# A change to a kernel

A Trainium2 kernel in Tile. Each change is traced through the code before it is run; then its result is given, and at the end why.

## The inputs

From the reference program:

~~~python
kernel_name = 'mk_macaron_d2_jaxref_r8_f7df9a'
~~~

The reference program's inputs, by name, type and shape:

~~~text
L0_attn_x: float32 [2, 1024, 256]
L0_attn_ln1_g: float32 [256]
L0_attn_ln1_b: float32 [256]
L0_attn_ln2_g: float32 [256]
L0_attn_ln2_b: float32 [256]
L0_attn_tm_decay: float32 [256]
L0_attn_tm_first: float32 [256]
L0_attn_tm_mk: float32 [1, 1, 256]
L0_attn_tm_mv: float32 [1, 1, 256]
L0_attn_tm_mr: float32 [1, 1, 256]
L0_attn_Wk: float32 [256, 256]
L0_attn_Wv: float32 [256, 256]
L0_attn_Wr: float32 [256, 256]
L0_attn_Wo: float32 [256, 256]
L0_attn_cm_mk: float32 [1, 1, 256]
L0_attn_cm_mr: float32 [1, 1, 256]
L0_attn_Wkey: float32 [1024, 256]
L0_attn_Wval: float32 [256, 1024]
L0_attn_Wcr: float32 [256, 256]
L0_ffn_gate_w: float32 [256, 8]
L0_ffn_w_gate: float32 [8, 256, 176]
L0_ffn_w_up: float32 [8, 256, 176]
L0_ffn_w_down: float32 [8, 176, 256]
L0_ffn_sw_gate: float32 [256, 352]
L0_ffn_sw_up: float32 [256, 352]
L0_ffn_sw_down: float32 [352, 256]
L1_attn_W_in: float32 [768, 256]
L1_attn_b_in: float32 [768]
L1_attn_W_out: float32 [256, 256]
L1_attn_b_out: float32 [256]
L1_ffn_gate_w: float32 [256, 32]
L1_ffn_wg: float32 [32, 256, 96]
L1_ffn_wu: float32 [32, 256, 96]
L1_ffn_wd: float32 [32, 96, 256]
L1_ffn_sg: float32 [256, 192]
L1_ffn_su: float32 [256, 192]
L1_ffn_sd: float32 [192, 256]
~~~

## The kernel

This version passes the check below. Parts that the changes do not touch are left out, as marked.

~~~python
from contextlib import ExitStack, contextmanager
import concourse.bass as bass
import concourse.tile as tile
from concourse import mybir
from concourse._compat import with_exitstack
from concourse.masks import make_identity, make_upper_triangular
F32 = mybir.dt.float32
I32 = mybir.dt.int32
AF = mybir.ActivationFunctionType
ALU = mybir.AluOpType
AX = mybir.AxisListType
P = 128
D = 256
DC = D // P
BATCH, SEQ = 2, 1024
NTOK = BATCH * SEQ
NT = NTOK // P
BT = 4
TB = BT * P
NB = NTOK // TB
TPB = SEQ // P
EPS = 1e-5
ROT = D // 2
FF = 4 * D
MOE = {
# ... lines 26 to 28 left out
def moe_blocks(m, tiles=NT):
    return (tiles * P * m["K"] + m["E"] * (P - 1)) // P
SURE = {"L0": moe_blocks(MOE["L0"]), "L1": 68}
ENGINES = (
# ... lines 33 to 38 left out
def macaron_kernel(ctx: ExitStack, tc: tile.TileContext, a: dict, out: bass.AP):
    nc = tc.nc
    ctx.enter_context(tc.block(schedule_with_timeline_sim=True))
    const = ctx.enter_context(tc.tile_pool(name="const", bufs=1))
    xpool = ctx.enter_context(tc.tile_pool(name="x", bufs=1))
    work = ctx.enter_context(tc.tile_pool(name="work", bufs=2))
    small = ctx.enter_context(tc.tile_pool(name="small", bufs=2))
    back = ctx.enter_context(tc.tile_pool(name="back", bufs=2))
    psum = ctx.enter_context(
        tc.tile_pool(name="psum", bufs=2, space=bass.MemoryType.PSUM)
    )
    def bank(tag, name):
        return psum.tile([P, TB], F32, tag=tag, name=name)
    ident = const.tile([P, P], F32, name="ident")
    make_identity(nc, ident)
    eps = const.tile([P, 1], F32, name="eps")
    nc.gpsimd.memset(eps, EPS)
    ones = const.tile([P, 1], F32, name="ones")
    nc.gpsimd.memset(ones, 1.0)
    SYNC = mybir.DependencyInfo(mybir.DependencyClass.Sync, mybir.DependencyReason.DATA)
    row128 = const.tile([P, P], F32, name="row128")
    with tc.tile_pool(name="numbers", bufs=1) as pool:
        numbers = pool.tile([P, P], I32, name="numbers")
# ... lines 62 to 64 left out
    before = const.tile([P, P], F32, name="before")
    make_upper_triangular(nc, before, 1.0, diag=False)
    every = const.tile([P, P], F32, name="every")
    nc.gpsimd.memset(every, 1.0)
    before128 = const.tile([P, 32], F32, name="before128")
    nc.vector.tensor_scalar(before128, before[:, 0:32], float(P), None, ALU.mult)
    upto128 = const.tile([P, 32], F32, name="upto128")
# ... lines 72 to 74 left out
    behind128 = const.tile([P, 32], F32, name="behind128")
    nc.vector.tensor_scalar(behind128, upto128, -1.0, float(P), ALU.mult, ALU.add)
    own128 = const.tile([P, 32], F32, name="own128")
    nc.vector.tensor_scalar(own128, ident[:, 0:32], float(P), None, ALU.mult)
    others128 = const.tile([P, 32], F32, name="others128")
    nc.vector.tensor_scalar(others128, own128, -1.0, float(P), ALU.mult, ALU.add)
    x = []
    for t in range(NT):
        xt = xpool.tile([P, D], F32, name=f"x{t}")
        x.append(xt)
    def load_x(b):
        for t in range(BT * b, BT * b + BT):
            nc.sync.dma_start(out=x[t], in_=a["x"][t * P : (t + 1) * P, :])
    def load_square(pool, name):
        rows, cols = a[name].shape
        w = pool.tile([P, rows // P, cols], F32, name=f"w_{name}")
        nc.sync.dma_start(out=w, in_=a[name].rearrange("(c p) o -> p c o", p=P))
        return w
    def statistics(src, n, name):
        mv = small.tile([P, n, 2], F32, tag="mv", name=f"mv_{name}", bufs=4)
        for i in range(n):
            st = small.tile([P, 6], F32, tag="st", name=f"st_{name}_{i}", bufs=4)
            nc.vector.bn_stats(st, src[i])
            nc.vector.bn_aggr(mv[:, i, :], st)
        rstd = small.tile([P, n], F32, tag="rstd", name=f"rstd_{name}", bufs=4)
        nc.scalar.activation(rstd, mv[:, :, 1], AF.Sqrt, bias=eps)
        nc.vector.reciprocal(rstd, rstd)
        shift = small.tile([P, n], F32, tag="shift", name=f"shift_{name}", bufs=4)
        nc.vector.scalar_tensor_tensor(shift, mv[:, :, 0], -1.0, rstd, ALU.mult, ALU.mult)
        return rstd, shift
    def normalize(src, dst, n, name):
        rstd, shift = statistics(src, n, name)
        for i in range(n):
            if i % 2:
                nc.scalar.activation(
                    dst[i], src[i], AF.Identity, bias=shift[:, i : i + 1], scale=rstd[:, i : i + 1]
                )
            else:
                nc.vector.tensor_scalar(
                    dst[i], src[i], rstd[:, i : i + 1], shift[:, i : i + 1], ALU.mult, ALU.add
                )
        return rstd, shift
    def transposed(src, c, name):
        pt = bank("pt", f"pt_{name}_{c}")
        for i in range(BT):
            nc.tensor.transpose(
                pt[:, i * P : (i + 1) * P], src[i][:, c * P : (c + 1) * P], ident
            )
        return pt
    def quad(pool, tag, name, bufs=None):
        t = pool.tile([P, BT, D], F32, tag=tag, name=name, bufs=bufs)
        return [t[:, i, :] for i in range(BT)]
    def route(w, lg, name, taken=None, comb=None):
        E, K = w["E"], w["K"]
        S = E + 8 - K
        s = small.tile([P, BT, S], F32, tag="s", name=f"s_{name}")
        nc.vector.memset(s, -1.0)
        sc = s[:, :, 0:E]
        if K == 2:
            mx = small.tile([P, BT], F32, tag="mx", name=f"mx_{name}")
# ... lines 135 to 139 left out
            tot = small.tile([P, BT], F32, tag="tot", name=f"tot_{name}")
# ... lines 141 to 144 left out
            )
        else:
            nc.scalar.activation(sc, lg, AF.Sigmoid)
        m8 = small.tile([P, BT, 8], F32, tag="m8", name=f"m8_{name}")
# ... lines 149 to 151 left out
        rest = small.tile([P, BT, S], F32, tag="rest", name=f"rest_{name}")
        for i in range(BT):
            nc.vector.match_replace(rest[:, i, :], m8[:, i, :], s[:, i, :], -2.0)
        if taken is None:
            taken = small.tile([P, BT, E], F32, tag="taken", name=f"taken_{name}")
        nc.vector.tensor_scalar(taken, rest[:, :, 0:E], -1.5, None, ALU.is_lt)
        if comb is None:
            comb = small.tile([P, BT, E], F32, tag="comb", name=f"comb_{name}")
# ... lines 160 to 162 left out
        else:
            tot = small.tile([P, BT], F32, tag="tot", name=f"tot_{name}")
# ... lines 165 to 171 left out
    def sparse_tiles(pool, layer):
        m = MOE[layer]
        E, H = m["E"], m["H"]
        C = -(-H // P)
        HP = H // C
        SH = 2 * H
        SU = -(-4 * H // TB)
        SC = -(-SH // P)
        rows = [(r, min(P, SH - r)) for r in range(0, SH, P)] if SH % P > 64 else [
            (k * (SH // SC), SH // SC) for k in range(SC)
        ]
        return dict(
            m,
            C=C,
            HP=HP,
            SH=SH,
            SU=SU,
            rows=rows,
            gu=pool.tile([P, DC, E, 2, H], F32, name=f"{layer}gu"),
            sgu=pool.tile([P, DC, SU, 2, SH // SU], F32, name=f"{layer}sgu"),
            sdown=pool.tile([P, SC, D], F32, name=f"{layer}sdown"),
            router=pool.tile([P, DC, E], F32, name=f"{layer}router"),
        )
    def load_sparse(w, layer, down_pool, pieces, after_first=None):
# ... lines 196 to 198 left out
        SH, SU, H, E = w["SH"], w["SU"], w["H"], w["E"]
        if down_pool is not None:
            w["down"] = down_pool.tile([w["HP"], E, w["C"], D], F32, name=f"{layer}down")
# ... lines 202 to 209 left out
        for k, (r, m) in enumerate(w["rows"]):
            nc.sync.dma_start(
                out=w["sdown"][0:m, k, :], in_=a[f"{layer}_down"][r : r + m, :]
            )
        if after_first is not None:
            after_first()
        step = E // pieces
        for lo in range(0, E, step):
            cols = slice(SH + lo * H, SH + (lo + step) * H)
            for z, k in enumerate(("gate", "up")):
                for c in range(DC):
# ... lines 221 to 225 left out
                    )
            if down_pool is not None:
                load_down(w, layer, lo, step)
    def load_down(w, layer, lo, n):
        cols = slice(w["SH"] + lo * w["H"], w["SH"] + (lo + n) * w["H"])
        nc.sync.dma_start(
            out=w["down"][:, lo : lo + n, :, :],
            in_=a[f"{layer}_down"][cols, :].rearrange(
                "(e c p) d -> p e c d", c=w["C"], p=w["HP"]
            ),
        )
    def fill_slots(xs, n, behind=None):
        zero = const.tile([P, D], F32, tag="zero", name=f"zero_{n}")
        nc.gpsimd.memset(zero, 0.0)
        d = nc.sync.dma_start(
            out=xs.rearrange("(n p) d -> p n d", p=P),
            in_=zero.unsqueeze(1).to_broadcast([P, n, D]),
        )
        if behind is not None:
            tc.add_manual_dep(d.ins, behind.name, SYNC, reason="not beside the blocks' loads")
    BLOCK = {"L0": 2.45, "L1": 1.41}
    SHARED = {"L0": 4.0, "L1": 4.8}
    CALL = 1.27
    still = const.tile([P, 96], F32, name="still")
    class Clock:
        now = pool = 0.0
        last = None
        block = {}
        threads = []
        calls = 0
        def called(self, d):
            self.last = d.ins
            self.pool = max(self.pool, self.now) + CALL
            self.calls += 1
            if self.calls % 3 == 0:
                for _ in range(5):
                    with tc.issue_after(self.last):
                        self.last = nc.gpsimd.memset(still, 0.0).ins
        def call(self, rank):
            yield self.pool + 0.01 * rank
            while self.pool > self.now:
                yield self.pool + 0.01 * rank
        def forget(self):
            self.last = None
            self.block.clear()
        def did(self, **kinds):
            for k, d in kinds.items():
                self.block[k] = d.ins
        def run(self, us):
            self.end = self.now + us
            while True:
                t = min(self.threads, default=None, key=lambda t: (t[0], t[1]))
                if t is None or t[0] > self.end:
                    break
                self.now = max(self.now, t[0])
                try:
                    t[0] = next(t[2])
                except StopIteration:
                    self.threads.remove(t)
            self.now = self.end
        def spent(self, us, gap):
            self.end += us
            return self.now + gap
        def begin(self, rank, thread):
            self.threads.append([self.now, rank, thread])
    clock = Clock()
    @contextmanager
    def in_turn():
        if clock.last is None:
            yield
        else:
            with tc.issue_after(clock.last):
                yield
    @contextmanager
    def behind_blocks():
        with ExitStack() as st:
            for d in clock.block.values():
                st.enter_context(tc.issue_after(d))
            yield
    HT = NT // 2
    QK = 3
    WHO = 4
    XB = 5
    def sparse_moe(layer, w, name, x, xs, ys, moe, given=None, out=None, bufs=2):
        E, K, H, C, HP = (w[k] for k in ("E", "K", "H", "C", "HP"))
        SH, SU, rows = w["SH"], w["SU"], w["rows"]
        NT = len(x)
        NB = NT // BT
        NBLK, sure = moe_blocks(w, NT), SURE[layer]
        first = [moe_blocks(w, BT * (g + 1)) for g in range(NB)]
        taken = moe.tile([P, NT, E], F32, tag="taken", name=f"taken_{name}", bufs=bufs)
        comb = moe.tile([P, NT, E], F32, tag="comb", name=f"comb_{name}", bufs=bufs)
        slot = moe.tile([P, NT, E], F32, tag="slot", name=f"slot_{name}", bufs=bufs)
        top = back.tile([P, NT, 8], F32, tag="top", name=f"top_{name}", bufs=2)
        idx = back.tile([P, NT, K], I32, tag="idx", name=f"idx_{name}", bufs=3)
        wk = back.tile([P, NT, K], F32, tag="wk", name=f"wk_{name}", bufs=2)
        who = moe.tile([1, P], I32, tag="who", name=f"who_{name}", bufs=bufs)
        used = moe.tile([1, 1], I32, tag="used", name=f"used_{name}", bufs=bufs)
        xn, xT = {}, {}
        if given is not None:
            xn[0], xT[0] = given
        scattered, stored, groups = [], [], []
        home = {"pool": moe}
        def places(t):
            h, i = divmod(t, HT)
            if h not in xn:
                pool = home["pool"]
                xn[h] = pool.tile([P, HT, D], F32, tag="xn", name=f"xn_{name}_{h}", bufs=2)
                xT[h] = pool.tile([P, DC, SEQ], F32, tag="xT", name=f"xTs_{name}_{h}", bufs=2)
            return xn[h], xT[h], i
        sent = {}
        def features_of(b, xb, xbT, o, sub):
            normalize(x[BT * b : BT * b + BT], xb, BT, sub)
            for c in range(DC):
                nc.scalar.copy(xbT[:, c, o * P : o * P + TB], transposed(xb, c, sub))
# ... lines 341 to 358 left out
        def plan(g):
# ... lines 360 to 366 left out
            count = small.tile([E, 1], F32, tag="count", name=f"count_{sub}", bufs=2)
            if g == 0:
                nc.vector.tensor_copy(count, pc[0:E, 0:1])
            else:
                nc.vector.tensor_tensor(count, pc[0:E, 0:1], groups[-1]["count"], ALU.add)
            over = small.tile([E, hi], F32, tag="over", name=f"over_{sub}")
            nc.vector.tensor_scalar(over, steps128[0:E, 0:hi], count, None, ALU.is_lt)
            cum = small.tile([E, 1], F32, tag="cum", name=f"cum_{sub}", bufs=5)
            nc.vector.tensor_reduce(cum, over, AX.X, ALU.add)
            own = cum
            if g > 0:
                own = small.tile([E, 1], F32, tag="own", name=f"own_{sub}", bufs=2)
                nc.vector.tensor_tensor(own, cum, groups[-1]["cum"], ALU.subtract)
            pr = bank("py", f"rank_{sub}")[:, 0 : BT * E].rearrange("p (t e) -> p t e", e=E)
            nc.tensor.matmul(pr, before, taken[:, lo:hi, :], start=True, stop=False)
            for t in range(BT - 1):
                nc.tensor.matmul(
                    pr[:, t + 1 : BT, :],
                    every,
                    taken[:, lo + t : lo + t + 1, :].to_broadcast([P, BT - 1 - t, E]),
                    start=False,
                    stop=False,
                )
            more, by = (own, before128) if g == 0 else (groups[-1]["count"], ident)
            nc.tensor.matmul(
                pr,
                more.to_broadcast([E, P]),
                by[0:E, 0:E].unsqueeze(1).to_broadcast([E, BT, E]),
                start=False,
                stop=True,
            )
            pb = bank("pt", f"far_{sub}")
            sums = [((own, before128),)]
            if g > 0:
                past = groups[-1]["cum"]
                sums = [((past, others128), (own, before128)), ((past, own128),), ((own, ident),)]
            for z, terms in enumerate(sums):
                for k, (v, m) in enumerate(terms):
                    nc.tensor.matmul(
# ... lines 406 to 408 left out
                        start=(k == 0),
                        stop=(k == len(terms) - 1),
                    )
            far = small.tile([P, 3, E], F32, tag="far", name=f"far_{sub}", bufs=2)
            n = len(sums)
            nc.vector.tensor_copy(
                far[:, 0:n, :], pb[:, 0 : n * E].rearrange("p (z e) -> p z e", e=E)
            )
            sl, tk = slot[:, lo:hi, :], taken[:, lo:hi, :]
            if g == 0:
                open_ = far[:, 0, :]
                nc.vector.scalar_tensor_tensor(sl, pr, 1.0, tk, ALU.add, ALU.mult)
            else:
                def wide(v):
                    return v.unsqueeze(1).to_broadcast([P, BT, E])
                was = groups[-1]["open"]
                step = small.tile([P, 2, E], F32, tag="step", name=f"step_{sub}", bufs=2)
                nc.vector.tensor_tensor(step[:, 0, :], far[:, 0, :], was, ALU.subtract)
# ... lines 427 to 430 left out
                nc.vector.tensor_tensor(sl, sl, tk, ALU.mult)
                open_ = step[:, 1, :]
                if g < NB - 1:
                    nc.vector.scalar_tensor_tensor(
                        open_, far[:, 2, :], 0.5, step[:, 0, :], ALU.is_gt, ALU.mult
                    )
                    nc.vector.tensor_tensor(open_, open_, was, ALU.add)
            for t in range(lo, hi):
                nc.vector.max(top[:, t, :], slot[:, t, :])
            nc.vector.tensor_scalar(idx[:, lo:hi, :], top[:, lo:hi, 0:K], -1.0, None, ALU.add)
            groups.append(dict(count=count, cum=cum, open=open_))
        def scatter(g, rank=0):
            for t in range(BT * g, BT * g + BT):
                for k in range(K):
                    yield from clock.call(rank)
                    with in_turn():
                        d = nc.gpsimd.indirect_dma_start(
                            out=xs,
                            out_offset=bass.IndirectOffsetOnAxis(
# ... lines 450 to 455 left out
                    tc.declare_no_dep(
                        d.ins, group=f"slots_{name}", reason="a slot is one pair's"
                    )
                    tc.add_to_no_dep_group(f"slots_{name}", d.ins)
                    scattered.append(d.ins)
        def owners():
            pc = bank("pt", f"ends_{name}")
            for g in range(NB):
                terms = [(upto128, groups[g]["cum"])]
                if g > 0:
                    terms.append((behind128, groups[g - 1]["cum"]))
                for k, (m, v) in enumerate(terms):
                    nc.tensor.matmul(
# ... lines 469 to 478 left out
            ends = small.tile([E, NB], F32, tag="ends", name=f"ends_{name}")
            nc.vector.tensor_copy(ends, pc[0:E, 0:NB])
            passed = small.tile([E, NB, P], F32, tag="passed", name=f"passed_{name}", bufs=1)
# ... lines 482 to 490 left out
            whole = small.tile([1, P], F32, tag="whole", name=f"whole_{name}", bufs=1)
# ... lines 492 to 498 left out
        def weights(h):
            ts = slice(HT * h, HT * h + HT)
            for k in range(K):
                same = moe.tile(
                    [P, HT, E], F32, tag="same", name=f"same_{name}_{h}_{k}", bufs=1
                )
                nc.vector.tensor_tensor(
                    same,
                    slot[:, ts, :],
                    top[:, ts, k : k + 1].to_broadcast([P, HT, E]),
                    ALU.is_equal,
                )
# ... lines 511 to 513 left out
        def part_of(t):
            parts[t] += 1
            if out is not None and parts[t] == 2:
                nc.sync.dma_start(out=out[t * P : (t + 1) * P, :], in_=x[t])
        def gates(dst, pg, width, sub):
            g = work.tile([P, width], F32, tag="g", name=f"g_{sub}", bufs=4)
            nc.scalar.activation(g, pg[:, 0:width], AF.Silu)
            nc.vector.tensor_tensor(dst, g, pg[:, width : 2 * width], ALU.mult)
        def shared_hidden(t):
            h = work.tile([P, SH], F32, tag="h", name=f"h_{name}_{t}")
            _, xbT, i = places(t)
            W = SH // SU
            for u in range(SU):
                pg = bank("pa" if u % 2 == 0 else "pb", f"pg_{name}_{t}_{u}")[:, 0 : 2 * W]
                for c in range(DC):
                    nc.tensor.matmul(
# ... lines 530 to 537 left out
        def turn(h, pieces, sub):
            pt = bank("pt", f"ph_{sub}")
            n = len(pieces)
            hT = work.tile([P, n, P], F32, tag="hT", name=f"hT_{sub}", bufs=3)
            for k, (r, m) in enumerate(pieces):
                nc.tensor.transpose(pt[0:m, k * P : (k + 1) * P], h[:, r : r + m], ident)
            lo = 0
            while lo < n:
                hi = lo
                while hi < n and pieces[hi][1] == pieces[lo][1]:
                    hi += 1
                m = pieces[lo][1]
# ... lines 550 to 553 left out
            return hT
        def shared(t0, t1):
            hs, hTs = {}, {}
            for q in range(t0, t1 + 2):
                if q < t1:
                    hs[q] = shared_hidden(q)
                if t0 <= q - 1 < t1:
                    hTs[q - 1] = turn(hs.pop(q - 1), rows, f"{name}_{q - 1}")
                if q >= t0 + 2:
                    t = q - 2
                    hT = hTs.pop(t)
                    py = bank("py", f"py_{name}_{t}")[:, 0:D]
                    for k, (r, m) in enumerate(rows):
                        nc.tensor.matmul(
# ... lines 568 to 570 left out
                            start=(k == 0),
                            stop=(k == len(rows) - 1),
                        )
                    nc.vector.scalar_tensor_tensor(x[t], py, 0.5, x[t], ALU.mult, ALU.add)
# ... lines 575 to 578 left out
        def fetch(b):
            xb = home["pool"].tile([P, D], F32, tag="xb", name=f"xb_{name}_{b}", bufs=XB)
            d = nc.sync.dma_start(out=xb, in_=xs[b * P : (b + 1) * P, :])
            for s in scattered:
                tc.add_manual_dep(d.ins, s.name, SYNC, reason="all tokens are at their slots")
            xbs[b] = xb
        def features(b):
            xb = xbs.pop(b)
            px = bank("pb", f"px_{name}_{b}")
            for c in range(DC):
                nc.tensor.transpose(
                    px[:, c * P : (c + 1) * P], xb[:, c * P : (c + 1) * P], ident
                )
            xbT = home["pool"].tile([P, DC, P], F32, tag="xbT", name=f"xbT_{name}_{b}", bufs=2)
            nc.scalar.copy(xbT.rearrange("p c t -> p (c t)"), px[:, 0 : DC * P])
            xbTs[b] = xbT
        def look_up(b):
            n = min(WHO, (sure if b < sure else NBLK) - b)
            regs = [nc.tensor.alloc_register(f"who_{name}_{b + i}") for i in range(n)]
            nc.tensor.load(regs, who[0:1, b : b + n])
            for i in range(n):
                ws[b + i] = nc.tensor.snap(regs[i], donate=True, min_val=0, max_val=E - 1)
        def inner(b):
            if b in (0, sure):
                look_up(b)
            xbT = xbTs.pop(b)
            e = ws[b]
            pg = bank("pa", f"pg_{name}_b{b}")[:, 0 : 2 * H]
            for c in range(DC):
# ... lines 608 to 613 left out
                )
            if (b + 1) % WHO == 0 and b + 1 < NBLK and b + 1 != sure:
                look_up(b + 1)
            h = work.tile([P, SH], F32, tag="h", name=f"h_{name}_b{b}")[:, 0:H]
            gates(h, pg, H, f"{name}_b{b}")
            bh[b] = h
        def outward(b):
            hT, e = bhT.pop(b), ws.pop(b)
            py = bank("py", f"py_{name}_b{b}")[:, 0:D]
            for k in range(C):
# ... lines 624 to 630 left out
            yb = home["pool"].tile([P, D], F32, tag="yb", name=f"yb_{name}_{b}", bufs=3)
            clock.did(vector=nc.vector.tensor_copy(yb, py), tensor=mm)
            d = nc.sync.dma_start(out=ys[b * P : (b + 1) * P, :], in_=yb)
            stored.append(d.ins)
        gathered, latest, ready = {}, {}, set()
        def gather(t, k):
            yk = back.tile([P, D], F32, tag="yk", name=f"yk_{name}_{t}_{k}", bufs=8)
            n = first[t // BT]
            with in_turn():
                d = nc.gpsimd.indirect_dma_start(
                    out=yk,
                    out_offset=None,
                    in_=ys[0 : n * P, :],
                    in_offset=bass.IndirectOffsetOnAxis(ap=idx[:, t, k : k + 1], axis=0),
                )
            clock.called(d)
            for s in stored[0:n]:
                tc.add_manual_dep(d.ins, s.name, SYNC, reason="the blocks are done")
            gathered[t, k] = yk
        def add_back(t, k):
            added = nc.vector.scalar_tensor_tensor(
                x[t], gathered.pop((t, k)), wk[:, t, k : k + 1], x[t], ALU.mult, ALU.add
            )
            latest["add"] = added.ins
            if k == K - 1:
                part_of(t)
        def combine(g, rank=0, lag=4):
            pairs = [(t, k) for t in range(BT * g, BT * g + BT) for k in range(K)]
            for n in range(len(pairs) + lag):
                if n < len(pairs):
                    yield from clock.call(rank)
                    gather(*pairs[n])
                else:
                    yield clock.now + 0.8
                if n >= lag:
                    with behind_blocks():
                        add_back(*pairs[n - lag])
        def some(b0, b1):
            for q in range(b0, b1 + 4):
                if q < b1:
                    fetch(q)
                if b0 <= q - 1 < b1:
                    features(q - 1)
                if b0 <= q - 2 < b1:
                    inner(q - 2)
                if b0 <= q - 3 < b1:
                    bhT[q - 3] = turn(bh.pop(q - 3), pieces, f"{name}_b{q - 3}")
                if q >= b0 + 4:
                    outward(q - 4)
                yield
        def blocks():
            g = 0
            for n, _ in enumerate(some(0, sure)):
                if g < NB and n == first[g] + 3:
                    ready.add(g)
                    g += 1
                yield BLOCK[layer]
            if sure < NBLK:
# ... lines 689 to 694 left out
                )
                with tc.If(n > sure):
                    for _ in some(sure, NBLK):
                        pass
# ... lines 699 to 701 left out
        return dict(
# ... lines 703 to 707 left out
            weights=weights,
            shared=shared,
            blocks=blocks,
            combine=combine,
            latest=latest,
            ready=ready,
            groups=NB,
        )
    rw = {}
    def load_rwkv(pool):
        for v in ("ln1_g", "ln1_b", "ln2_g", "ln2_b", "tm_first", "tm_mk", "tm_mv", "tm_mr", "cm_mk", "cm_mr"):
            t = pool.tile([P, DC], F32, name=f"v_{v}")
            with nc.allow_non_contiguous_dma(reason="256 numbers, once"):
                nc.sync.dma_start(out=t, in_=a[v].rearrange("(c p) -> p c", p=P))
            rw[v] = t
            if "_m" in v:
                u = pool.tile([P, DC], F32, name=f"u_{v}")
                nc.vector.tensor_scalar(u, t, -1.0, 1.0, ALU.mult, ALU.add)
                rw[f"1-{v}"] = u
        for m in ("WkT", "WvT", "WrT", "WoT", "WcrT", "WkeyT", "WvalT"):
            rw[m] = load_square(pool, m)
    def shifted(src, g, bias, tag, b, before, name):
        n = quad(rw["in"], "xn", f"n_{name}", bufs=1)
        normalize(src, n, BT, name)
        hT = rw["in" if tag == "h1T" else "pool"].tile(
            [P, DC, TB + 1], F32, tag=tag, name=f"hT_{name}", bufs=2
        )
        if before is None:
            nc.vector.memset(hT[:, :, 0:1], 0.0)
        else:
            nc.vector.tensor_copy(hT[:, :, 0:1], before[:, :, TB : TB + 1])
        for c in range(DC):
# ... lines 740 to 747 left out
    def mixed(hT, v, tag, name):
        o = rw["in" if tag == "mk" else "pool"].tile(
            [P, DC, TB], F32, tag=tag, name=f"{tag}_{name}", bufs=1
        )
        for c in range(DC):
            t = rw["in"].tile([P, TB], F32, tag="mixt", name=f"mixt_{tag}_{name}_{c}", bufs=2)
            nc.scalar.activation(t, hT[:, c, 0:TB], AF.Copy, scale=rw[f"1-{v}"][:, c : c + 1])
            nc.vector.scalar_tensor_tensor(
                o[:, c, :], hT[:, c, 1 : TB + 1], rw[v][:, c : c + 1], t, ALU.mult, ALU.add
            )
        return o
    def across(ps, w, oc, src):
        for c in range(DC):
            nc.tensor.matmul(
                ps,
                w[:, c, oc * P : (oc + 1) * P],
                src[:, c, :],
                start=(c == 0),
                stop=(c == DC - 1),
            )
    def down(ps, src, i, w):
        n = w.shape[1]
        for c in range(n):
            nc.tensor.matmul(
                ps,
                src[:, c, i * P : (i + 1) * P],
                w[:, c, :],
                start=(c == 0),
                stop=(c == n - 1),
            )
    held = {}
    def time_mix_job(b):
        name = f"tm_{b}"
        xb = x[BT * b : BT * b + BT]
        def prep():
            xl = quad(rw["in"], "xl", f"xl_{name}", bufs=3)
            normalize(xb, xl, BT, f"{name}_a")
            before = held[("h", b - 1)] if b * TB % SEQ else None
            held["h", b] = shifted(xl, rw["ln1_g"], rw["ln1_b"], "h1T", b, before, name)
            held["xl", b] = xl
        def main():
# ... lines 789 to 792 left out
            rv = pool.tile([P, DC, TB], F32, tag="rv", name=f"rv_{name}", bufs=1)
            for oc in range(DC):
# ... lines 795 to 800 left out
                ww = pool.tile([P, TB], F32, tag="ww", name=f"ww_{name}_{oc}", bufs=1)
                nc.scalar.activation(ww, pk, AF.Identity, bias=rw["tm_first"][:, oc : oc + 1])
                dp = pool.tile([P, TB], F32, tag="dp", name=f"dp_{name}_{oc}", bufs=1)
                nc.vector.scalar_tensor_tensor(dp, ww, -1e38, ww, ALU.max, ALU.subtract)
                e2 = pool.tile([P, TB], F32, tag="e2", name=f"e2_{name}_{oc}", bufs=1)
                nc.scalar.activation(e2, dp, AF.Exp, scale=-1.0)
                av = pool.tile([P, TB], F32, tag="av", name=f"av_{name}_{oc}", bufs=1)
# ... lines 808 to 810 left out
                sr = pool.tile([P, TB], F32, tag="sr", name=f"sr_{name}_{oc}", bufs=1)
# ... lines 812 to 820 left out
    def channel_mix_job(b):
        name = f"cm_{b}"
        xb = x[BT * b : BT * b + BT]
        def prep():
            before = held[("h2", b - 1)] if b * TB % SEQ else None
            held["h2", b] = shifted(
                held["xl", b], rw["ln2_g"], rw["ln2_b"], "h2T", b, before, name
            )
            for i in range(BT):
                nc.gpsimd.tensor_tensor(xb[i], xb[i], held["xl", b][i], ALU.add)
        def main():
            pool = rw["pool"]
# ... lines 833 to 836 left out
            sk = pool.tile([P, FF // P, TB], F32, tag="sk", name=f"sk_{name}", bufs=1)
# ... lines 838 to 842 left out
            for i in range(BT):
                pr = bank("pb", f"pcr_{name}_{i}")[:, 0:D]
                down(pr, cr, i, rw["WcrT"])
                sr = pool.tile([P, D], F32, tag="csr", name=f"csr_{name}_{i}", bufs=2)
# ... lines 847 to 853 left out
    at = {}
    def load_attention(pool):
        at["WinT"] = load_square(pool, "WinT")
        at["WoutT"] = load_square(pool, "WoutT")
        for k, n in (("b_in", 3 * D), ("b_out", D)):
            at[k] = pool.tile([P, n], F32, name=f"bc_{k}")
            nc.sync.dma_start(out=at[k], in_=a[k].partition_broadcast(P))
        at["turns"] = pool.tile([P, 2, TPB, ROT // 2], F32, name="at_turns")
    def load_turns(moe):
        for t in range(TPB):
            both = moe.tile([P, 2, ROT], F32, tag="turn", name=f"turn_table_{t}", bufs=2)
            for k, table in enumerate(("cos", "sin")):
                nc.sync.dma_start(out=both[:, k, :], in_=a[table][t * P : (t + 1) * P, :])
            nc.vector.tensor_copy(
                at["turns"][:, :, t, :],
                both.rearrange("p k (n two) -> p k n two", two=2)[:, :, :, 1],
            )
    def wait(done):
        while not done():
            yield clock.now + 1.0
    def attend(s, moe, added, result):
        name = f"at_{s}"
        xs = x[TPB * s : TPB * s + TPB]
        xl = moe.tile([P, TPB, D], F32, tag="xn", name=f"axl_{name}", bufs=2)
        xT = moe.tile([P, DC, SEQ], F32, tag="xT", name=f"axT_{name}", bufs=2)
        ss = small.tile([P, TPB], F32, tag="ss", name=f"ss_{name}")
        minus = {}
        def norms(g):
# ... lines 882 to 888 left out
            more = small.tile([P, BT], F32, tag="more", name=f"more_{name}_{g}")
# ... lines 890 to 894 left out
        def tile_of(t):
# ... lines 896 to 906 left out
            qk = moe.tile([P, 2, D], F32, tag="qk", name=f"qk_{name}_{t}", bufs=QK)
# ... lines 908 to 912 left out
            turn = moe.tile([P, 2, ROT], F32, tag="turn", name=f"turn_{name}_{t}", bufs=2)
            pairs = qk.rearrange("p q (n two) -> p q n two", two=2)[:, :, 0 : ROT // 2, :]
            turned = turn.rearrange("p q (n two) -> p q n two", two=2)
            sines = at["turns"][:, 1, t, :].unsqueeze(1).to_broadcast([P, 2, ROT // 2])
            nc.vector.scalar_tensor_tensor(
                turned[:, :, :, 0], pairs[:, :, :, 1], -1.0, sines, ALU.mult, ALU.mult
            )
            nc.vector.tensor_tensor(turned[:, :, :, 1], pairs[:, :, :, 0], sines, ALU.mult)
            nc.vector.tensor_tensor(
                pairs,
                pairs,
                at["turns"][:, 0, t, :].unsqueeze(1).unsqueeze(3).to_broadcast([P, 2, ROT // 2, 2]),
                ALU.mult,
# ... lines 926 to 944 left out
        for g in range(TPB // BT):
            yield from wait(lambda: g in added)
            with behind_blocks():
                norms(g)
            yield clock.now + 8.0
            for t in range(g * BT, (g + 1) * BT):
                with behind_blocks():
                    tile_of(t)
                yield clock.spent(2.6, 4.6)
# ... lines 954 to 956 left out
        wA = moe.tile([P, DC, D], F32, tag="qk", name=f"wA_{name}", bufs=QK)
        pA = bank("pt", f"pA_{name}")
        A = small.tile([P, DC], F32, tag="A", name=f"A_{name}")
# ... lines 960 to 974 left out
        def out_of(t):
            po = bank("py", f"po_{name}_{t}")[:, 0:D]
            down(po, xT, t, wA)
            g, i = divmod(t, BT)
            nc.vector.scalar_tensor_tensor(
                xs[t], po, minus[g][:, i : i + 1], xs[t], ALU.add, ALU.add
            )
        result.update(out_of=out_of, given=(xl, xT))
    def run(jobs, begun):
        for j, (_, main) in enumerate(jobs):
            nxt = jobs[j + 1][0] if j + 1 < len(jobs) and j + 1 >= begun else None
            for n, _ in enumerate(main()):
                if nxt is not None and n == 1:
                    nxt()
                    nxt = None
            if nxt is not None:
                nxt()
    xs, ys = {}, {}
    for k, layer, tiles in (("L0", "L0", NT), ("A", "L1", HT), ("B", "L1", HT)):
        n = moe_blocks(MOE[layer], tiles)
        xs[k] = tc.dram_tile([n * P, D], F32, name=f"xs_{k}")
        ys[k] = tc.dram_tile([n * P, D], F32, name=f"ys_{k}")
    load_x(0)
    l0_stack = ExitStack()
    l0_pool = l0_stack.enter_context(tc.tile_pool(name="l0", bufs=1, side="right"))
    w0 = sparse_tiles(l0_pool, "L0")
    def rest_of_x():
        for b in range(1, NB):
            load_x(b)
        fill_slots(xs["L0"], moe_blocks(MOE["L0"]))
    load_sparse(w0, "L0", l0_pool, 4, after_first=rest_of_x)
    rwkv = [time_mix_job(0)]
    def slots_of(b):
        def slots():
            m0["prep"](b)
            m0["plan"](b)
            every_step(m0["scatter"](b))
        return slots
    for b in range(1, NB):
        rwkv += [time_mix_job(b), channel_mix_job(b - 1)]
    rwkv.append(channel_mix_job(NB - 1))
    def all_of(part):
        for us in part:
            clock.run(us)
    def every_step(part):
        clock.pool = 0.0
        for _ in part:
            clock.pool = 0.0
    def given_rows(m, groups, added, rank=0):
        for g in groups:
            yield from wait(lambda: g in m["ready"])
            yield clock.now + 3.0
            yield from m["combine"](g, rank)
            added.add(g)
    def begin(m):
        for g in range(m["groups"]):
            m["prep"](g)
            m["plan"](g)
            every_step(m["scatter"](g))
        m["owners"]()
    fill = []
    def settle(*done):
        while not all(d() for d in done):
            clock.run(next(fill[0], 0.0) if fill else 1.0)
            while fill and fill[0].gi_frame is None:
                fill.pop(0)
    def filled():
        while fill:
            all_of(fill.pop(0))
    with ExitStack() as rwkv_stack:
        weights = rwkv_stack.enter_context(tc.tile_pool(name="rwkvw", bufs=1))
        rw["in"] = rwkv_stack.enter_context(tc.tile_pool(name="rwkv_in", bufs=1))
        begun = 2
        with tc.tile_pool(name="moe_L0_0", bufs=1) as pool:
            m = sparse_moe("L0", w0, "L0_0", x, xs["L0"], ys["L0"], pool, bufs=1)
            begin(m)
            load_rwkv(weights)
            for h in range(2):
                m["weights"](h)
            every_step(m["shared"](0, HT))
            added = set()
            def first_jobs():
                for b in range(begun):
                    yield from wait(lambda: b in added)
                    rwkv[b][0]()
            clock.begin(0, given_rows(m, range(NB), added))
            clock.begin(1, first_jobs())
            all_of(m["blocks"]())
            all_of(m["shared"](HT, NT))
            settle(lambda: NB - 1 in added)
        for h in range(2):
            fill_slots(xs["AB"[h]], moe_blocks(MOE["L1"], HT), behind=m["latest"]["add"])
            fill_slots(
                ys["AB"[h]][SURE["L1"] * P :, :],
                moe_blocks(MOE["L1"], HT) - SURE["L1"],
                behind=m["latest"]["add"],
            )
        clock.forget()
        rw["pool"] = rwkv_stack.enter_context(tc.tile_pool(name="rwkv", bufs=1))
        early_pool = l0_stack.enter_context(tc.tile_pool(name="early", bufs=1, side="right"))
# ... lines 1075 to 1083 left out
        )
        run(rwkv, begun)
    moe_pool = ctx.enter_context(tc.tile_pool(name="moe", bufs=1))
    l1_pool = ctx.enter_context(tc.tile_pool(name="l1", bufs=1))
    w1 = sparse_tiles(l1_pool, "L1")
    load_sparse(w1, "L1", None, 4)
    m0["home"]["pool"] = moe_pool
    for b in range(NB):
        slots_of(b)()
    m0["owners"]()
    every_step(m0["shared"](0, HT))
    for h in range(2):
        m0["weights"](h)
    m1, m2 = {}, {}
    summed0 = {0}
    added0, summed, ready1, ready2 = set(), {0}, [set(), set()], [set(), set()]
    sent1, sent2 = [set(), set()], [set(), set()]
    def half(n, h, **more):
        k = "AB"[h]
        return sparse_moe(
            "L1", w1, f"L1_{n}{k}", x[HT * h : HT * h + HT], xs[k], ys[k], moe_pool, **more
        )
    def onward(m, g, planned):
        with behind_blocks():
            m["prep"](g)
        yield clock.spent(3.0, 12.0)
        with behind_blocks():
            m["plan"](g)
        yield clock.spent(2.0, 7.0)
        planned.add(g)
    def first_pass(h):
        for g in range(2):
            yield from wait(lambda: 2 * h + g in added0)
            if g == 0:
                yield from wait(lambda: h in summed0)
                m1[h] = half(0, h)
            yield from onward(m1[h], g, ready1[h])
        with behind_blocks():
            m1[h]["owners"]()
            m1[h]["weights"](0)
        yield clock.now
    def second_pass(h):
        added, result = set(), {}
        clock.begin(1, given_rows(m1[h], range(2), added, 2 * h + 1))
        yield from wait(lambda: h in summed)
        yield from attend(h, moe_pool, added, result)
        m2[h] = half(
            1,
            h,
            given=result["given"],
            out=out[HT * h * P : (HT * h + HT) * P, :],
        )
        for g in range(2):
            with behind_blocks():
                for t in range(BT * g, BT * g + BT):
                    result["out_of"](t)
            yield clock.spent(3.6, 6.0)
            yield from onward(m2[h], g, ready2[h])
        with behind_blocks():
            m2[h]["owners"]()
            m2[h]["weights"](0)
        yield clock.now
    def sends(m, planned, sent, h, rank):
        for g in range(2):
            yield from wait(lambda: g in planned[h])
            yield from m[h]["scatter"](g, rank)
            sent[h].add(g)
    def between():
        yield from given_rows(m0, (0, 1), added0)
        yield from wait(lambda: 0 in ready1[0])
        yield from m1[0]["scatter"](0)
        yield from given_rows(m0, (2,), added0)
        yield from wait(lambda: 1 in ready1[0])
        yield from m1[0]["scatter"](1)
        sent1[0].add(1)
        yield from given_rows(m0, (3,), added0)
        for g in range(2):
            yield from wait(lambda: g in ready1[1])
            yield from m1[1]["scatter"](g)
        sent1[1].add(1)
    clock.begin(0, between())
    for h in range(2):
        clock.begin(1 + h, first_pass(h))
    all_of(m0["blocks"]())
    all_of(m0["shared"](HT, NT))
    summed0.add(1)
    settle(lambda: 1 in ready1[0])
    l0_stack.close()
    at_pool = ctx.enter_context(tc.tile_pool(name="attention", bufs=1, side="right"))
    w1["down"] = at_pool.tile([w1["HP"], w1["E"], w1["C"], D], F32, name="L1down")
    for lo in range(0, w1["E"], 8):
        load_down(w1, "L1", lo, 8)
    load_attention(at_pool)
    load_turns(moe_pool)
    fill.append(m1[0]["shared"](0, HT))
    settle(lambda: 1 in sent1[0])
    filled()
    clock.begin(1, second_pass(0))
    clock.begin(0, sends(m2, ready2, sent2, 0, 0))
    all_of(m1[0]["blocks"]())
    settle(lambda: 1 in sent1[1])
    fill.append(m1[1]["shared"](0, HT))
    clock.begin(3, second_pass(1))
    clock.begin(2, sends(m2, ready2, sent2, 1, 2))
    all_of(m1[1]["blocks"]())
    settle(lambda: 1 in ready2[0])
    filled()
    summed.add(1)
    fill.append(m2[0]["shared"](0, HT))
    settle(lambda: 1 in sent2[0])
    done = [set(), set()]
    clock.begin(4, given_rows(m2[0], range(2), done[0], 4))
    all_of(m2[0]["blocks"]())
    settle(lambda: 1 in ready2[1])
    filled()
    all_of(m2[1]["shared"](0, 2))
    settle(lambda: 1 in sent2[1])
    clock.begin(5, given_rows(m2[1], range(2), done[1], 5))
    all_of(m2[1]["blocks"]())
    all_of(m2[1]["shared"](2, HT))
    settle(lambda: 1 in done[0], lambda: 1 in done[1])
def kernel(**inputs):
    import numpy as np
    import concourse.bacc as bacc
    from concourse.bass_utils import run_bass_kernel_spmd
    i = {k: np.asarray(v) for k, v in inputs.items()}
    f32 = np.float32
    def experts(w):
        return w.transpose(1, 0, 2).reshape(w.shape[1], -1)
    arrays = {"x": i["L0_attn_x"].reshape(NTOK, D)}
    for layer, src, (g, u, d, sg, su, sd) in (
        ("L0", "L0_ffn_", ("w_gate", "w_up", "w_down", "sw_gate", "sw_up", "sw_down")),
        ("L1", "L1_ffn_", ("wg", "wu", "wd", "sg", "su", "sd")),
    ):
        w = {k: i[src + k] for k in (g, u, d, sg, su, sd)}
        arrays[f"{layer}_router"] = i[src + "gate_w"]
        arrays[f"{layer}_gate"] = np.concatenate([w[sg], experts(w[g])], axis=1)
        arrays[f"{layer}_up"] = np.concatenate([w[su], experts(w[u])], axis=1)
        arrays[f"{layer}_down"] = np.concatenate([w[sd], w[d].reshape(-1, D)], axis=0)
    for k in ("ln1_g", "ln1_b", "ln2_g", "ln2_b", "tm_first", "tm_mk", "tm_mv", "tm_mr", "cm_mk", "cm_mr"):
        arrays[k] = i[f"L0_attn_{k}"].reshape(D)
    for k in ("Wk", "Wv", "Wr", "Wo", "Wcr", "Wkey", "Wval"):
        arrays[f"{k}T"] = i[f"L0_attn_{k}"].T
    arrays["WinT"] = i["L1_attn_W_in"].T
    arrays["WoutT"] = i["L1_attn_W_out"].T
    arrays["b_in"] = i["L1_attn_b_in"]
    arrays["b_out"] = i["L1_attn_b_out"]
    inv = f32(1) / (10000.0 ** (np.arange(0, ROT, 2) / ROT)).astype(f32)
    ang = np.repeat(np.arange(SEQ, dtype=f32)[:, None] * inv[None, :], 2, axis=-1)
    sign = np.tile(np.array([-1.0, 1.0], f32), ROT // 2)
    arrays["cos"] = np.cos(ang).astype(f32)
    arrays["sin"] = (np.sin(ang) * sign).astype(f32)
    nc = bacc.Bacc("TRN2", target_bir_lowering=False, num_devices=1)
    sent, aps = {}, {}
    for k, v in arrays.items():
        v = np.ascontiguousarray(v)
        sent[f"in_{k}"] = v
        aps[k] = nc.dram_tensor(
            f"in_{k}", v.shape, mybir.dt.from_np(v.dtype), kind="ExternalInput"
        ).ap()
    out = nc.dram_tensor("out", (NTOK, D), F32, kind="ExternalOutput").ap()
    with tile.TileContext(nc) as tc:
        macaron_kernel(tc, aps, out)
    r = run_bass_kernel_spmd(nc, [sent], core_ids=[0])
    return r.results[0]["out"].reshape(BATCH, SEQ, D)
~~~

## The check

Each version is built for the chip and then run in the instruction-level simulator with its race detector on. The run must end, and the outputs must be finite and agree with the reference within bounds. A version can fail by a data race, a semaphore race, a deadlock, NaN or inf, wrong values, a read of memory that it has not written, or a refusal by the build. The simulator fills memory that was never written with NaN and refuses most reads of bytes that still belong to an earlier tile. Tile gives a tile its slot at its first write; tiles of one tag take their slots in the order in which the code first writes them, while other ready work may be reordered; a deadlock over slots is found when the kernel is built. The race detector takes semaphore waits and drains, with what follows from them, as order. Queue order serves between TensorE's matmuls and transposes, except in the row-tile case below; on another engine it does not order a compute instruction's write after an earlier compute instruction's read, whatever the distance. It also counts as data races, when nothing orders them, two engines on one PSUM bank and 32-partition quadrant, reads included; two matmuls from different row tiles of one tiling mode into one bank and quadrant; and two Pool instructions in which different Q7 cores both read or both write the same 16 partitions, the cores being counted from each operand's start partition. A wait on an engine's compute instruction covers its earlier compute instructions. Most reads of SBUF or PSUM bytes last written under another tensor's name are refused, padding included.

## Change 1, to the kernel above

~~~diff
--- before.py
+++ after.py
@@ -246,27 +246,42 @@
     BLOCK = {"L0": 2.45, "L1": 1.41}
     SHARED = {"L0": 4.0, "L1": 4.8}
     CALL = 1.27
+    PAUSE = 1.4
     still = const.tile([P, 96], F32, name="still")
+    pauses = {"on": True}
     class Clock:
         now = pool = 0.0
-        last = None
         block = {}
         threads = []
-        calls = 0
+        row = []
+        still = None
         def called(self, d):
-            self.last = d.ins
+            self.row.append(d.ins)
             self.pool = max(self.pool, self.now) + CALL
-            self.calls += 1
-            if self.calls % 3 == 0:
-                for _ in range(5):
-                    with tc.issue_after(self.last):
-                        self.last = nc.gpsimd.memset(still, 0.0).ins
+            if len(self.row) == 3:
+                if pauses["on"]:
+                    self.pause()
+                else:
+                    self.row.clear()
+                    self.still = d.ins
+        def pause(self):
+            with ExitStack() as st:
+                for ins in self.row:
+                    st.enter_context(tc.issue_after(ins))
+                d = nc.gpsimd.memset(still, 0.0)
+            for _ in range(4):
+                with tc.issue_after(d.ins):
+                    d = nc.gpsimd.memset(still, 0.0)
+            self.row.clear()
+            self.still = d.ins
+            self.pool += PAUSE
         def call(self, rank):
             yield self.pool + 0.01 * rank
             while self.pool > self.now:
                 yield self.pool + 0.01 * rank
         def forget(self):
-            self.last = None
+            self.row.clear()
+            self.still = None
             self.block.clear()
         def did(self, **kinds):
             for k, d in kinds.items():
@@ -291,11 +306,12 @@
     clock = Clock()
     @contextmanager
     def in_turn():
-        if clock.last is None:
+        with ExitStack() as st:
+            for ins in [clock.still] if clock.still is not None else []:
+                st.enter_context(tc.issue_after(ins))
+            for ins in clock.row:
+                st.enter_context(tc.issue_after(ins))
             yield
-        else:
-            with tc.issue_after(clock.last):
-                yield
     @contextmanager
     def behind_blocks():
         with ExitStack() as st:
@@ -655,16 +671,24 @@
             if k == K - 1:
                 part_of(t)
         def combine(g, rank=0, lag=4):
-            pairs = [(t, k) for t in range(BT * g, BT * g + BT) for k in range(K)]
-            for n in range(len(pairs) + lag):
-                if n < len(pairs):
-                    yield from clock.call(rank)
-                    gather(*pairs[n])
-                else:
-                    yield clock.now + 0.8
-                if n >= lag:
+            open_ = []
+            def add(n):
+                while len(open_) > n:
                     with behind_blocks():
-                        add_back(*pairs[n - lag])
+                        add_back(*open_.pop(0))
+            for t in range(BT * g, BT * g + BT):
+                for k in range(K):
+                    since = clock.now
+                    for due in clock.call(rank):
+                        yield due
+                        if clock.now - since > 3 * CALL + PAUSE:
+                            add(0)
+                    gather(t, k)
+                    open_.append((t, k))
+                    add(lag)
+            for n in range(lag):
+                yield clock.now + 0.8
+                add(lag - 1 - n)
         def some(b0, b1):
             for q in range(b0, b1 + 4):
                 if q < b1:
@@ -1200,6 +1224,7 @@
     settle(lambda: 1 in sent2[1])
     clock.begin(5, given_rows(m2[1], range(2), done[1], 5))
     all_of(m2[1]["blocks"]())
+    pauses["on"] = False
     all_of(m2[1]["shared"](2, HT))
     settle(lambda: 1 in done[0], lambda: 1 in done[1])
 def kernel(**inputs):
~~~

### Trace

1. The diff, hunk by hunk.
- Hunk 1: adds `PAUSE` and `pauses`. `Clock.last` and `calls` give way to `row` and `still`. `pause()` issues five GpSimd memsets of the const tile `still` [128, 96] and adds 1.4 to `pool`.
- Hunk 2: `in_turn` sets `issue_after` edges to `clock.still` and to every entry of `clock.row`.
- Hunk 3: `combine` keeps a list `open_` and may add back early. It touches tag `yk` (pool `back`, bufs=8), `x[t]`, `wk`, `idx`, `ys`, and the output store through `part_of`.
- Hunk 4: `pauses["on"] = False` before the last `shared(2, HT)`.
No tile, shape, PSUM bank or engine is new.

2. Names. Does the class attribute `still = None` hide the tile? In `pause`, `nc.gpsimd.memset(still, 0.0)` uses the bare name. A method does not see class scope, so the name resolves to `still = const.tile([P, 96], F32, name="still")`. `self.still` only ever holds an instruction or None. `clock.last` was used in `called`, `forget` and `in_turn`, all rewritten. The tail of `scatter` is partly left out.

3. GpSimd queue order, by hand.
- Call 1: `still` is None and `row` is empty, so no edge; `row=[d1]`.
- Call 2: behind d1.
- Call 3: behind d1, d2; `len(self.row) == 3`, so memset m1 goes behind d1..d3, m2..m5 chain, `still=m5`.
- Call 4: behind m5.
The old code gave d1, d2, d3, m1..m5, d4 through `self.last`: the same chain. Every edge points to an instruction already traced, so the edges alone form no cycle.
One difference: `forget` now clears `row`, so the count of three restarts, where `calls` ran on. That shifts where the memsets fall. With pauses off, `self.still = d.ins` keeps the chain on the third DMA.

4. The memsets write the same bytes from partition 0, so each Q7 core writes its own 16 partitions in every one. The rule on different cores meeting on the same partitions is not triggered. The write-after-write between them is on a pool tile whose access history Tile tracks. Nothing printed reads `still`.

5. `combine` without early adds, n = BT·K pairs, lag=4.
- Pairs 0..3: gathered, `open_` grows to 4, `add(4)` does nothing.
- Pair 4: length 5, pair 0 is added. Old code: `n >= lag` added `pairs[0]` after gathering pair 4. Same.
- Last pair n−1: pair n−5 is added, four remain.
- Tail: `add(3)`, `add(2)`, `add(1)`, `add(0)`, one pair each, so `open_` ends empty before `added.add(g)`.
With an early `add(0)` the list drains first-in first-out. Each pair is appended once and popped once, after its `gather` filled `gathered[t, k]`. `if k == K - 1: part_of(t)` still fires after the k < K−1 adds of that tile. If the list is shorter in the tail, `while len(open_) > n` skips.

6. Does the rewritten wait behave like `yield from`? `for due in clock.call(rank): yield due` passes on the same values. After a resume `add(0)` runs, which does not touch `pool` or `now`, then `call` tests `self.pool > self.now`. `add` is a plain function and never yields. The threshold is 3·1.27 + 1.4 = 5.21; an uncontended wait is at most 1.27 + 1.4 = 2.67, so it fires when other threads take the turns.

7. Can `yk` run out of its 8 slots? A slot frees after its `add_back`. One thread holds at most 5 unadded tiles for an instant and 4 across a yield. Two threads: 4 held by one, 4 by the other, and a further gather makes 9 in trace order, with its own add of the oldest traced only after it.
Is that a cycle? The ninth gather needs one release. The gathering thread's oldest add reads a tile gathered earlier, updates `x[t]`, and sits behind `clock.block` instructions traced earlier. It has no edge to the ninth gather, so the scheduler may run it first. The slot frees.
Where do two threads overlap? `given_rows(m1[0])` with rank 1, `m1[1]` rank 3, `m2[0]` rank 4, `m2[1]` rank 5. Each starts a `blocks` phase after the previous one and waits on its `ready`. More than 8 unadded tiles resolve the same way while the adds depend only on earlier-traced work. The early `add(0)` lowers the count held by a starved thread.

8. Moving adds earlier in the trace: is a read of the unmodified `x[t]` overtaken? `prep(g)` normalizes `x` before `plan` and `scatter`, long before `combine`. `shared` reads `xbT` from `places(t)` and does `x[t] = py·0.5 + x[t]`, which commutes with `add_back` up to rounding. `parts[t] == 2` gates the output store whichever part comes second. `wk` is written in `weights`, whose last lines are left out.

9. `PAUSE` stretches the model clock, so the interleaving of traced work changes. Which orderings rest on time and not on a gate?
- `weights(0)` in `first_pass(h)` follows `planned.add(1)` in the same resume, since `onward` ends without a further yield. So `owners` and `weights` are traced when `ready1[h]` gets 1, before `sent1` and `blocks`. The same holds for `m2`.
- `blocks` follows `settle(lambda: 1 in sent…)`, so `scattered` is complete at `fetch`.
- `gather` reads `stored[0:n]` after `g in m["ready"]`, set at `n == first[g] + 3`, the trip whose `outward(q - 4)` stores block first[g]−1. The setting for groups beyond `sure` is left out.
- Readers of the summed `x` wait on `added0`, `summed0`, `added`, `summed`.
- `ys["A"]` is rewritten by `m2[0]` blocks only after `sent2[0]`, which follows `attend`, which waits for both groups in `added`.
- `l0_stack.close()` follows `settle(lambda: 1 in ready1[0])`; `combine` uses `back` tiles and `x[t]`, which outlive it.
These are gates, not delays.

10. Tag rotation under the new timing. `idx` has bufs=3, `wk` and `top` bufs=2, over m0, m1[0], m1[1], m2[0], m2[1]. `wk` of m1[1] needs m0's slot; its gate `3 in added0` means all m0 adds are traced. `wk` of m2[0] needs m1[0]'s, released after `attend(0)`'s waits; m2[1] needs m1[1]'s likewise. `xn` and `xT` are shared between `attend(1)` and m2[0], `qk` between `attend(1)` and `attend(0)`; `attend(1)` waits on `1 in summed`, set after `ready2[0]`. The order of these first writes follows gates, except between m1[1] and m2[0], where it rests on the clock. Finer interleaving with PSUM tags lies partly in left-out lines.

11. Termination of `settle`. In `every_step`, `clock.pool = 0.0` is reset each step, so `PAUSE` does not accumulate. In `run`, `now` advances by the step given and the lowest due time is served, so waiting threads get their turn.

12. Weighing. No printed line gives a certain fault. The queue chain is equivalent, each pair is added exactly once, and data order is held by gates. The possible fault is a slot deadlock found at build, from the altered interleaving combined with `issue_after` edges. The riskiest new access is the early `add_back` reading `yk` and updating `x[t]`; it is closed by `open_.append((t, k))` coming after `gather(t, k)`. The version is expected to pass.

Verdict before the run: it passes the check (chance of passing: 80 in 100).

### Result

The version deadlocked.

~~~text
DeadlockException: Deadlock detected!
Tile h_L1_1A_b68_14458 (needed by I-14437, BassTileConditionalBlock from kernel.py::720) is waiting for a slot of tag 'h' of pool 'work' (bufs=2); only 1 of that tag's slots is held (by h_L1_1A_4_12042), but this control-flow block can't start until as many are free as its body uses.
If the tiles on a line above must be live at the same time, raise bufs= for their tag or give some of them another tag.
  line 1270, in kernel: with tile.TileContext(nc) as tc:
~~~

## Trying a fix

The If body of `L1_1A` (`m2[0]`), whose first block is b68 (`SURE["L1"]` is 68), needs both slots of tag `h`; `h_L1_1A_4` holds one. That tile comes from `shared_hidden(4)` of the fill `m2[0]["shared"](0, HT)`. `shared` traces `turn(hs.pop(4))`, its reader, one trip later, but `settle(lambda: 1 in sent2[0])` stops as soon as the scatter is sent, and `m2[0]["blocks"]()` follows while `filled()` comes only after them. So the release waits on work traced behind the If. `self.pool += PAUSE` and the restarted row moved the scatter's end, likely into the middle of the fill. The repair below leaves no shared pass half traced before the blocks. Draining it there keeps the pauses; the `m1[0]` fill is already drained so, and the `m1[1]` fill starts only after its blocks.

~~~diff
--- before.py
+++ after.py
@@ -1216,4 +1216,5 @@
     fill.append(m2[0]["shared"](0, HT))
     settle(lambda: 1 in sent2[0])
+    filled()
     done = [set(), set()]
     clock.begin(4, given_rows(m2[0], range(2), done[0], 4))
~~~

`filled()` runs the suspended pass to its end, so every `h` tile of it has its `turn` traced before the If and both slots can be freed. During the drain `second_pass(1)` and its scatter advance further before the blocks of `m2[0]`; they wait on `added`, `summed` and `ready2`, all independent of those blocks, and `wk`, `top` and `xT` there need only slots whose readers are traced. The remaining risk is another slot clash in the shifted interleaving or a left-out line. Chance of passing: 80 in 100.

The patched version passed the check.

The run confirms that ending the fill before the `m2[0]` blocks removes the deadlock; it was not run on a chip. The patch cures the fault for the check and keeps the whole change. What remained of the fill is now traced before the blocks, and no longer in the `settle(lambda: 1 in ready2[1])` and the `filled()` after them. That the pause moved the stop into the fill stays a guess, marked likely. No other printed fill is left open at an If.

## Why change 1 failed

The deciding rule comes from the message: a control-flow block cannot start until as many slots of a tag are free as its body uses. A tile whose last reader is traced behind that block, and cannot be reordered before it, can never free its slot in time.

The passing kernel has the same `settle` and `all_of(m2[0]["blocks"]())` lines. Only its clock protected it, likely by ending `settle` with no `h` held.

On a chip. The build stops while the instructions are being ordered, so no program exists and nothing reaches a chip.

The trace in hindsight. Step 9 asked the right question, "Which orderings rest on time and not on a gate?", and closed with "These are gates, not delays." Its list left out how far `settle` advances `fill[0]`, which the clock alone decides. Step 11 read `settle` only for termination. Step 10 checked `idx`, `wk`, `top`, `xn`, `xT` and `qk`, but not `h`, which `shared_hidden` and `inner` share at bufs=2.

Comparing the three `fill.append` sites shows the hazard: only for `m2[0]` does a `settle` stand between the append and the blocks with no `filled()` after it. The exact stop depends on left-out values, but the exposure was printed.

Step 12 named a slot deadlock from altered interleaving, but tied it to `issue_after` edges, which the message does not involve. The figure 5.21 in step 6 recounts correctly; 2.67 leaves out `0.01 * rank`, at most 0.05, which does not change the conclusion there.

To carry over. When a change alters a trace-time clock that interleaves generators, list every generator that can be left suspended and the tiles it has written whose last reader is not yet traced. Check those tags against any `tc.If` traced before it resumes, since that block needs its slots free before it starts.
